# A change to a kernel

A Trainium2 kernel in Tile. Each change is traced through the code before it is run; then its result is given, and at the end why.

## The inputs

From the reference program:

~~~python
kernel_name = 'mk_seq_preln_d4_jaxref_r8_6b16f7'
~~~

The reference program's inputs, by name, type and shape:

~~~text
L0_attn_x: float32 [8, 512, 128]
L0_attn_Wq: float32 [128, 128]
L0_attn_Wk: float32 [128, 64]
L0_attn_Wv: float32 [128, 64]
L0_attn_memory: float32 [64, 64]
L0_attn_memory_norm: float32 [64]
L0_attn_memory_weight: float32 [1]
L0_ffn_gate_v: float32 [8, 128]
L0_ffn_gate_g: float32 [8]
L0_ffn_gate_b: float32 [8]
L0_ffn_w1_v: float32 [8, 512, 128]
L0_ffn_w1_g: float32 [8, 512]
L0_ffn_b1: float32 [8, 512]
L0_ffn_w2_v: float32 [8, 128, 512]
L0_ffn_w2_g: float32 [8, 128]
L0_ffn_b2: float32 [8, 128]
L1_attn_qK: float32 [128, 128]
L1_attn_qV: float32 [128, 128]
L1_attn_kK: float32 [128, 128]
L1_attn_kV: float32 [128, 128]
L1_attn_vK: float32 [128, 128]
L1_attn_vV: float32 [128, 128]
L1_attn_pK: float32 [128, 128]
L1_attn_pV: float32 [128, 128]
L1_attn_fK: float32 [512, 128]
L1_attn_fV: float32 [512, 128]
L1_ffn_Wg: float32 [128, 6]
L1_ffn_bg: float32 [6]
L1_ffn_W1: float32 [6, 128, 256]
L1_ffn_b1: float32 [6, 256]
L1_ffn_W2: float32 [6, 256, 128]
L1_ffn_b2: float32 [6, 128]
L2_attn_fw_in_w: float32 [512, 128]
L2_attn_fw_conv_w: float32 [256, 1, 4]
L2_attn_fw_conv_b: float32 [256]
L2_attn_fw_xproj_w: float32 [40, 256]
L2_attn_fw_dt_w: float32 [256, 8]
L2_attn_fw_dt_b: float32 [256]
L2_attn_fw_Alog: float32 [256, 16]
L2_attn_fw_Dp: float32 [256]
L2_attn_fw_out_w: float32 [128, 256]
L2_attn_bw_in_w: float32 [512, 128]
L2_attn_bw_conv_w: float32 [256, 1, 4]
L2_attn_bw_conv_b: float32 [256]
L2_attn_bw_xproj_w: float32 [40, 256]
L2_attn_bw_dt_w: float32 [256, 8]
L2_attn_bw_dt_b: float32 [256]
L2_attn_bw_Alog: float32 [256, 16]
L2_attn_bw_Dp: float32 [256]
L2_attn_bw_out_w: float32 [128, 256]
L2_attn_proj_w: float32 [128, 256]
L2_attn_proj_b: float32 [128]
L2_attn_ln_w: float32 [128]
L2_attn_ln_b: float32 [128]
L2_ffn_gate_W: float32 [128, 8]
L2_ffn_W1: float32 [8, 128, 64]
L2_ffn_b1: float32 [8, 64]
L2_ffn_W2: float32 [8, 64, 128]
L2_ffn_b2: float32 [8, 128]
L2_ffn_Ws1: float32 [128, 64]
L2_ffn_bs1: float32 [64]
L2_ffn_Ws2: float32 [64, 128]
L2_ffn_bs2: float32 [128]
L2_ffn_route_scale: float32 []
L3_attn_Wq: float32 [128, 128]
L3_attn_Wk: float32 [128, 128]
L3_attn_Wv: float32 [128, 128]
L3_ffn_gate_w: float32 [16, 128]
L3_ffn_expert_bias: float32 [16]
L3_ffn_w_gate: float32 [16, 128, 128]
L3_ffn_w_up: float32 [16, 128, 128]
L3_ffn_w_down: float32 [16, 128, 128]
L3_ffn_shared_gate_w: float32 [128, 128]
L3_ffn_shared_up_w: float32 [128, 128]
L3_ffn_shared_down_w: float32 [128, 128]
~~~

## The kernel

This version passes the check below. Parts that the changes do not touch are left out, as marked.

~~~python
from contextlib import ExitStack, nullcontext
import concourse.bass as bass
import concourse.tile as tile
from concourse import mybir
from concourse._compat import with_exitstack
from concourse.masks import make_identity
F32 = mybir.dt.float32
F32R = mybir.dt.float32r
BF16 = mybir.dt.bfloat16
I32 = mybir.dt.int32
AF = mybir.ActivationFunctionType
ALU = mybir.AluOpType
AX = mybir.AxisListType
PSUM = bass.MemoryType.PSUM
DRAM = bass.MemoryType.DRAM
P = 128
NB = 8
S = 512
NI = 4
D = 128
# ... lines 21 to 33 stand in the diff
        self.vp = ctx.enter_context(tc.tile_pool(name="small", bufs=2))
        self.tp = ctx.enter_context(tc.tile_pool(name="wide", bufs=NT))
        self.x = self.cp.tile([P, NB, NI, D], F32, name="xres")
        self.ident = self.cp.tile([P, P], F32, name="ident")
        make_identity(nc, self.ident)
        self.mhalf = self.cp.tile([P, 16], F32, name="mhalf")
        nc.gpsimd.memset(self.mhalf, -0.5)
        self.col = self.cp.tile(list(I["cols"].shape), F32, name="cols")
        nc.sync.dma_start(self.col, I["cols"])
        nb = I["rows"].shape[0]
        self.row = self.cp.tile([P, nb], F32, name="rows")
        nc.sync.dma_start(self.row, I["rows"].rearrange("(o n) -> o n", o=1).broadcast_to([P, nb]))
        self.cache = {}
    def at(self, t, f):
        self.todo.append((t, len(self.todo), f))
    def span(self, t0, t1, fs):
        for n, f in enumerate(fs):
            self.at(t0 + (t1 - t0) * (n + 0.5) / len(fs), f)
# ... lines 52 to 55 left out
    def nm(self, name):
        self.n += 1
        return f"{name}_{self.n}"
    def T(self, name, dtype=F32):
        return self.tp.tile([P, 512], dtype, tag="T", name=self.nm(name), bufs=NT)
    def V(self, name, shape, dtype=F32, bufs=2):
        return self.vp.tile(list(shape), dtype, tag=name, name=self.nm(name), bufs=bufs)
    def C(self, name, shape, dtype=F32):
        return self.cp.tile(list(shape), dtype, tag=name, name=self.nm(name), bufs=1)
    def ps(self, tag, name):
        return self.psum.tile([P, 512], F32, tag=tag, name=self.nm(name), bufs=PB[tag])
    def pa(self, name):
        return self.ps("a", name)
    def pb(self, name):
        return self.ps("b", name)
    def pm(self, name):
        return self.ps("m", name)
    def cols(self, name, n=None):
        a, b = COLS[name]
        return self.col[:, a:b]
# ... lines 76 to 81 stand in the diff
        self.mm(out, w[0], x[0], start, False)
        self.mm(out, w[0], x[1], False, False)
        self.mm(out, w[1], x[0], False, stop)
    def tr(self, out, in_, start=True, stop=True):
        self.nc.tensor.matmul(out, lhsT=in_, rhs=self.ident, is_transpose=True, start=start, stop=stop)
    def load(self, name, sl=None, dtype=F32):
        t = self.T(name, dtype)
        ap = self.I[name]
        ap = ap if sl is None else ap[:, sl]
        w = ap.shape[-1]
# ... lines 92 to 96 left out
    def wsplit(self, w, name):
        hi, lo = self.T(name + "h", F32R), self.T(name + "l", F32R)
        self.nc.gpsimd.tensor_copy(hi, w)
        self.nc.gpsimd.tensor_tensor(lo, w, hi.bitcast(F32), ALU.subtract)
# ... lines 101 to 107 stand in the diff
        nc = self.nc
        st = self.V("lnst", [P, NI, 6])
        mv = self.V("lnmv", [P, NI, 2])
        rs = self.V("lnrs", [P, NI])
        for i in range(NI):
            nc.vector.bn_stats(st[:, i, :], src[:, i, :])
            nc.vector.bn_aggr(mv[:, i, :], st[:, i, :])
# ... lines 115 to 120 left out
    def trp(self, h, name):
        p = self.pm(name)
        for i in range(NI):
            self.tr(p[:, i * P : (i + 1) * P], h[:, i * P : (i + 1) * P])
        return p
# ... lines 126 to 132 stand in the diff
            self.cache[key] = f()
        return self.cache[key]
def blk(t, i, w=P):
    return t[:, i * w : (i + 1) * w]
def v3(t, n):
    return t.rearrange("p (i d) -> p i d", i=n)
# ... lines 139 to 156 left out
            nc.gpsimd.memset(t[:, :, 8:9], 1.0)
class AttnUnit:
# ... lines 159 to 165 stand in the diff
        def q():
            self.msp = k.msp[hg % 2]
            self.qs, self.ks = self.ops()
            p = k.pm("qstk")
# ... lines 170 to 182 stand in the diff
        return [q, kk]
    def stage_max(self):
        k, nc = self.k, self.k.nc
        st = []
        def score(i, gs):
            n = P * (i + 1) if self.causal else S
            def f():
                ps = self.pS("s")
                for o, g in enumerate(gs):
                    k.mm(ps[:, o * n : (o + 1) * n], blk(self.rq, i), self.rk[g][:, :n])
                mx = blk(self.msp, i).rearrange("p (g c) -> p g c", c=32)[:, gs[0] : gs[-1] + 1, 24]
                if self.causal:
                    for o, g in enumerate(gs):
                        junk = k.V("junk", [P, S], BF16)
                        nc.vector.tensor_tensor_reduce(
                            junk[:, :n], ps[:, o * n : (o + 1) * n], k.maskS[:, S - n :], 1.0, -3.0e38, ALU.add, ALU.max, mx[:, o : o + 1]
                        )
                else:
                    nc.vector.tensor_reduce(mx, ps[:, : len(gs) * n].rearrange("p (g t) -> p g t", t=n), AX.X, ALU.max)
# ... lines 202 to 212 left out
    def stage_prob(self):
        k, nc = self.k, self.k.nc
        st = []
        def prob(js, g):
            def f():
                ps = self.pT("t")
                pt = k.T("pt")
                o = 0
                for j in js:
                    c0 = j * P if self.causal else 0
                    n = S - c0
                    k.mm(ps[:, o : o + n], blk(self.rk[g], j), self.rq2[:, c0:], stop=not self.causal)
                    if self.causal:
# ... lines 226 to 232 stand in the diff
                if js[0] == 0:
                    self.po = k.pm("po")
                for j in js:
                    c0 = j * P if self.causal else 0
                    for g in range(4):
# ... lines 238 to 244 stand in the diff
        for js in jss:
            for g in (2, 3, 0, 1):
                st.append(prob(js, g))
            if prev is not None:
                st.append(av(prev))
            prev = js
        st.append(av(prev))
# ... lines 252 to 260 left out
def attn_layer(k, t, U, batches, prep, units_of, post):
    at = lambda t0, t1, fs: k.span(t + U * t0, t + U * t1, fs)
    for b in range(batches):
# ... lines 264 to 267 left out
        for hg, un in enumerate(units):
            u = 4 * b + hg
            at(u - 0.6, u - 0.5, un.stage_stack())
            mx = un.stage_max()
# ... lines 272 to 276 left out
def l0a(k, t, batches, U=15.0):
    nc = k.nc
    d0 = {}
    def setup():
        k.once("attn", lambda: attn_consts(k))
        w = k.load("l0_w")
# ... lines 283 to 289 stand in the diff
        d0["w"], d0["1-w"] = w1, w1m
    k.at(t - 4 * U, setup)
    st8 = {}
    def prep(b):
        x = k.x[:, b]
        d = st8[b] = {}
        def f0():
            d["hT"] = k.transposed(k.ln(x, "h"), "hT")
        def f1():
            p = k.pm("pq")
            k.mm(p, d0["wq"], d["hT"])
            d["q"] = k.split(p, "q")
            t, e, a, sg = k.T("et"), k.T("ee"), k.T("ea"), k.T("sg")
# ... lines 303 to 310 stand in the diff
            nc.gpsimd.tensor_scalar(a, a, -0.5, 2.0, ALU.mult, ALU.add)
            nc.gpsimd.tensor_tensor(e, e, a, ALU.mult)
            nc.gpsimd.tensor_tensor(e, e, t, ALU.mult)
            nc.gpsimd.tensor_tensor(sg, sg, e, ALU.add)
        def f2():
# ... lines 316 to 322 stand in the diff
            p = k.pm("pv")
            for i in range(NI):
                k.mm(blk(p, i, 64), blk(d["hT"], i), d0["wv"])
            for i in range(NI):
                nc.vector.tensor_copy(k.vx[b % 2][i][:, :8, :8], blk(p, i, 64).rearrange("p (h d) -> p h d", h=8))
        def f4():
            pn, pn3 = k.pm("pn"), k.pm("pn")
# ... lines 330 to 349 left out
        def f(i):
            def g():
                p, rr = attn_out(k, units, i)
                nc.vector.tensor_scalar(rr, rr, d0["1-w"], None, ALU.mult)
                t = k.V("t", [P, 16, 8])
                nc.vector.tensor_tensor(t, p[:, :, :8], rr.unsqueeze(2).broadcast_to([P, 16, 8]), ALU.mult)
                nc.gpsimd.tensor_tensor(x[:, i], x[:, i], t.rearrange("p h d -> p (h d)"), ALU.add)
            return g
# ... lines 358 to 364 left out
def topk_mask(k, sc, E, K, out=None):
    nc = k.nc
    mx = k.V(f"mx{K}", [P, NI, 8])
# ... lines 368 to 380 left out
def l0f(k, t, batches, done, Q=8.0, setup_at=0.0):
    nc, tc = k.nc, k.tc
    d0 = {"last": []}
    groups = [list(range(g, min(g + NG, batches))) for g in range(0, batches, NG)]
    def setup0():
        d0["w1"] = k.vp.tile([P, 8 * 512], F32, tag="big", name="l0f_w1", bufs=2)
        d0["w2"] = k.vp.tile([P, 8 * 512], F32, tag="big", name="l0f_w2", bufs=2)
# ... lines 388 to 415 left out
    def wscale(ss, g, out):
        n = ss.shape[1]
        nc.gpsimd.tensor_tensor(ss, ss, k.cols("half")[:, :n], ALU.pow)
# ... lines 419 to 421 left out
    def setup1(e):
        def f():
# ... lines 424 to 435 stand in the diff
        nc.vector.tensor_copy(d0["sb"][:, :, 0:4], d0["ss1"].rearrange("p (e c) -> p e c", c=4))
        nc.vector.tensor_copy(d0["sb"][:, :, 4:8], k.cols("b1").rearrange("p (e c) -> p e c", c=4))
        wscale(d0["ss2"], k.cols("g2T"), d0["ss2"])
    def setup4(e):
        def f():
# ... lines 441 to 447 stand in the diff
    def gate(g, b):
        x = k.x[:, b]
        d = d0[b] = {}
        def f():
# ... lines 452 to 456 left out
            hT = k.transposed(d["h"], "hT")
            pg = k.pm("pg")
            for i in range(NI):
                k.mm(pg[:, i * 8 : i * 8 + 8], blk(hT, i), d0["gw"])
            lg = k.V("lg", [P, NI, 8])
            nc.vector.tensor_tensor(lg, v3(pg[:, :32], NI), k.rows("gb").unsqueeze(1).broadcast_to([P, NI, 8]), ALU.add)
# ... lines 463 to 469 stand in the diff
            j = b - groups[g][0]
            topk_mask(k, lg, 8, 2, out=d0["mk", g].rearrange("p e i -> p i e")[:, NI * j : NI * (j + 1), :])
# ... lines 472 to 500 left out
            nc.vector.tensor_copy(d0["slot", g], sl)
# ... lines 502 to 511 left out
        def f():
            j = b - groups[g][0]
            for i in range(NI):
                for c in range(2):
                    o = nc.gpsimd.indirect_dma_start(
                        out=d0["hs", g],
                        out_offset=bass.IndirectOffsetOnAxis(ap=d0["slot", g][:, NI * j + i, c : c + 1], axis=0),
                        in_=blk(d0[b]["h"], i),
                        in_offset=None,
                    )
                    for q in d0["sc", g]:
                        tc.declare_no_dep(o.ins, q.ins.name, reason="two tokens' rows differ")
                    d0["sc", g].append(o)
        return f
    def quad(g, q):
        d = {}
        def f0():
# ... lines 529 to 533 left out
        def f2(j):
            def f():
# ... lines 536 to 544 left out
                w1, sb = k.T("w1t"), k.V("sbt", [P, 8])
                nc.vector.tensor_copy(w1, d0["w1"][:, bass.ds(ev * 512, 512)])
                nc.vector.tensor_copy(sb, d0["sb"].rearrange("p e c -> p (e c)")[:, bass.ds(ev * 8, 8)])
# ... lines 548 to 554 stand in the diff
                last.append((v.ins, m.ins))
            return f
        def f3():
            nc.sync.dma_start(d0["ys", g][q * 512 : (q + 1) * 512].rearrange("(j p) d -> p j d", p=P), v3(d["ys"], 4))
        return f0, [f1] + [f2(j) for j in range(4)] + [f3]
    def combine(g, b):
        x = k.x[:, b]
        def f():
            j = b - groups[g][0]
            for c in range(2):
                y = k.T("yg")
                for i in range(NI):
                    nc.gpsimd.indirect_dma_start(
                        out=blk(y, i),
                        out_offset=None,
                        in_=d0["ys", g],
                        in_offset=bass.IndirectOffsetOnAxis(ap=d0["slot", g][:, NI * j + i, c : c + 1], axis=0),
                    )
                nc.vector.tensor_tensor(x, x, v3(y, NI), ALU.add)
# ... lines 574 to 591 left out
def softmax_rows(k, ps, nset, width):
    nc = k.nc
    sc = 128 ** -0.5
    mx = k.V(f"smx{nset}", [P, nset])
    sm = k.V(f"ssm{nset}", [P, nset])
    v = ps.rearrange("p (k n) -> p k n", n=width)
    nc.vector.tensor_reduce(mx, v, AX.X, ALU.max)
    nc.vector.tensor_scalar(mx, mx, -sc, None, ALU.mult)
# ... lines 600 to 606 stand in the diff
    nc = k.nc
    d0 = {}
# ... lines 609 to 617 left out
    def prep(b):
        x = k.x[:, b]
        d = st8[b] = {}
        def f0():
# ... lines 622 to 624 left out
        def f1(i):
            def f():
                ps = k.pm("ps")
                k.mm(ps[:, :384], blk(d["hT"], i), d0["k3"])
                pr, sm = softmax_rows(k, ps[:, :384], 3, P)
                pn = k.T("pn")
                nc.gpsimd.tensor_tensor(v3(pn[:, :384], 3), v3(pr[:, :384], 3), sm.unsqueeze(2).broadcast_to([P, 3, P]), ALU.mult)
                d["pr"].append(pn)
            return f
        def pT(q):
            p = k.pm("pp")
# ... lines 636 to 642 stand in the diff
                t = pT(q)
                p = k.pm("c")
                k.mm(p, d0[w], t)
                d[key] = k.split(p, key)
            return f
        def f3():
            t = pT(2)
# ... lines 650 to 659 left out
    def post(b, units):
        x = k.x[:, b]
        d = {}
        def g0(i):
            def f():
                if i == 0:
                    d["o"] = k.T("o")
                p, rr = attn_out(k, units, i)
                nc.vector.tensor_tensor(
                    blk(d["o"], i).rearrange("p (h d) -> p h d", h=16), p[:, :, :8], rr.unsqueeze(2).broadcast_to([P, 16, 8]), ALU.mult
                )
            return f
        def g1():
            oT = k.transposed(d["o"], "oT")
            ps = k.pm("pso")
# ... lines 675 to 677 left out
        def g2():
            pr, sm = d["p"]
# ... lines 680 to 687 left out
        def g3(i):
            def f():
                xin = v3(st8[b]["xin"], NI)
                ps = k.pm("pf")
                k.mm(ps, blk(d["h2T"], i), d0["fk"])
                pr, sm = softmax_rows(k, ps, 1, S)
                fT = k.transposed(pr, "fT")
                pf = k.pm("pfo")
                for c in range(4):
                    k.mm(pf[:, :D], blk(fT, c), blk(d0["fv"], c), start=(c == 0), stop=(c == 3))
                nc.vector.scalar_tensor_tensor(xin[:, i], pf[:, :D], sm, xin[:, i], ALU.mult, ALU.add)
                nc.gpsimd.tensor_tensor(x[:, i], x[:, i], xin[:, i], ALU.add)
# ... lines 700 to 702 left out
def l1f_setup(k, t):
    d0 = {}
    def f():
        d0["w1"] = [k.wsplit(w, "w1") for w in k.load_all("l1f_w1")]
        d0["w2"] = k.load_all("l1f_w2")
        d0["s"] = k.load("l1f_s")
    k.at(t, f)
    return d0
def l1f(k, b, d0):
    nc = k.nc
    x = k.x[:, b]
    d = {}
# ... lines 715 to 721 stand in the diff
        pg = k.pm("pg")
        for i in range(NI):
            k.mm(pg[:, i * 6 : i * 6 + 6], blk(hT, i), d0["s"][:, 0:6])
        lg = k.V("lg", [P, NI, 8])
        nc.vector.memset(lg[:, :, 6:], -2.9e38)
        nc.vector.tensor_tensor(lg[:, :, :6], v3(pg[:, :24], NI), k.rows("bg").unsqueeze(1).broadcast_to([P, NI, 6]), ALU.add)
# ... lines 728 to 734 stand in the diff
        nc.vector.reciprocal(sm, sm)
        nc.vector.tensor_tensor(cb, cb, sm.unsqueeze(2).broadcast_to([P, NI, 8]), ALU.mult)
    def f2():
        p = k.pm("cTp")
# ... lines 739 to 745 stand in the diff
        nc.vector.tensor_tensor(x, x, v3(pb, NI), ALU.add)
    def f3(e):
        def f():
            hh = []
            for c in range(2):
                ph = k.pa("ph")
                n = 2 * e + c
# ... lines 753 to 759 stand in the diff
                    n = 2 * e + c
                    k.mm(blk(py, i), blk(hh[c], i), blk(d0["w2"][n // 4], n % 4), start=(c == 0), stop=(c == 1))
            for i in range(NI):
                nc.vector.scalar_tensor_tensor(x[:, i], blk(py, i), d["cb"][:, i, e : e + 1], x[:, i], ALU.mult, ALU.add)
        return f
    return [f0, f1, f2], [f3(e) for e in range(6)]
def l2a_setup(k, t):
    nc = k.nc
    d0 = {}
    def f0():
# ... lines 770 to 777 left out
        for dr in range(2):
            for tt in range(2):
                cw = k.T("cw")
                nc.sync.dma_start(cw, k.I["l2_cw"][dr, tt].rearrange("(o n) -> o n", o=1).broadcast_to([P, 512]))
                wi = w[0][:, dr * 256 : (dr + 1) * 256]
                nc.gpsimd.tensor_tensor(cw.rearrange("p (t c) -> p t c", t=2), cw.rearrange("p (t c) -> p t c", t=2), wi.unsqueeze(1).broadcast_to([P, 2, 256]), ALU.mult)
# ... lines 784 to 790 stand in the diff
            nc.vector.tensor_scalar(blk(dg, q), k.ident, k.cols("dp")[:, q : q + 1], None, ALU.mult)
        w = k.load_all("l2_wo")
        p = k.pm("wf")
# ... lines 794 to 800 stand in the diff
    k.at(t + 10, f1)
    return d0
# ... lines 803 to 816 stand in the diff
    x = k.x[:, b]
    d = {}
# ... lines 819 to 852 stand in the diff
            pd = k.pm("pd")
# ... lines 854 to 862 stand in the diff
    def delta(dr, hf):
        def f():
            pt = k.pm("pt")
            k.mm(pt, blk(d0["dt"], 2 * dr + hf), d["xd", dr])
            q = 2 * dr + hf
            r = d["dl", dr, hf] = softplus(k, pt, k.cols("db")[:, q : q + 1])
            du = d["du", dr, hf] = k.T("du")
            nc.gpsimd.tensor_tensor(du, r, d["u", dr, hf], ALU.mult)
        return f
    def state(dr, n):
        def f():
            if n == 0:
                d["y", dr] = yv = [k.pa("y") for _ in range(2)]
                for hf in range(2):
                    for i in range(NI):
                        o = (i % 2) * 256 + hf * P
                        k.mm(yv[i // 2][:, o : o + P], blk(d["u", dr, hf], i), blk(d0["dg"], 2 * dr + hf), start=(hf == 0 and i % 2 == 0), stop=False)
            yv = d["y", dr]
            pb = k.pb("pb")
            k.mm(pb, blk(d0["sel"], n), d["bc", dr])
# ... lines 883 to 894 stand in the diff
                nc.vector.tensor_tensor_scan(rv(h), rv(da), rv(db), 0.0, ALU.mult, ALU.add)
                hc = k.T("hc")
                nc.gpsimd.tensor_tensor(hc, h, cs, ALU.mult)
                last = n == 15 and hf == 1
                for i in range(NI):
                    o = (i % 2) * 256 + hf * P
                    k.tr(yv[i // 2][:, o : o + P], blk(hc, i), start=False, stop=last and i % 2 == 1)
        return f
    def gated(dr):
        def f():
            yz = []
            for q in range(2):
                yz.append(k.T("yz"))
                nc.vector.tensor_tensor(yz[q], d["y", dr][q], d["z", dr, q], ALU.mult)
            for hf in range(2):
                p = k.pm("yTp")
# ... lines 911 to 917 stand in the diff
        for i in range(NI):
            for dr in range(2):
                for hf in range(2):
                    k.mm(blk(po, i), blk(d["yT", dr, hf], i), blk(d0["wf"], 2 * dr + hf), start=(dr + hf == 0), stop=False)
            k.mm(blk(po, i), blk(d["hT"], i), d0["ph"], start=False)
        o = k.T("o")
        nc.vector.tensor_tensor(v3(o, NI), v3(po, NI), k.rows("pb").unsqueeze(1).broadcast_to([P, NI, D]), ALU.add)
        hn = v3(k.ln(v3(o, NI), "hn"), NI)
# ... lines 926 to 934 stand in the diff
    def f():
        w = k.load_all("l2f_w")
        d0["w1"] = k.wsplit(w[0], "w1")
        d0["w2"] = w[1]
        d0["ws1"] = [t[:, :P] for t in k.wsplit(w[2], "ws1")]
        d0["ws2"], d0["b2"], d0["wg"] = blk(w[2], 1), blk(w[2], 2), w[2][:, 384:392]
        d0["es"] = k.load("c_es", dtype=F32R)
        d0["cb"] = [k.T("cb") for _ in range(2)]
        for t in d0["cb"]:
            nc.gpsimd.memset(t, 0.0)
            nc.gpsimd.memset(v3(t, NI)[:, :, 8:9], 1.0)
            nc.gpsimd.memset(v3(t, NI)[:, :, 24:25], 1.0)
    k.at(t, f)
    return d0
def l2f(k, b, d0):
    nc = k.nc
    x = k.x[:, b]
    d = {}
# ... lines 953 to 966 stand in the diff
        nc.vector.tensor_tensor(mk, sc, mk, ALU.mult)
        sm = k.V("sm", [P, NI])
        nc.vector.tensor_reduce(sm, mk, AX.X, ALU.add)
        nc.vector.reciprocal(sm, sm)
        for o in (0, 16):
            nc.vector.tensor_tensor(cb[:, :, o : o + 8], mk, sm.unsqueeze(2).broadcast_to([P, NI, 8]), ALU.mult)
# ... lines 973 to 979 stand in the diff
        def f():
            ph = k.pa("ph")
# ... lines 982 to 994 stand in the diff
        for i in range(NI):
            for c in range(5):
                k.mm(blk(py, i), blk(d["hh", c], i), blk(d0["w2"], c) if c < 4 else d0["ws2"], start=(c == 0), stop=False)
            k.mm(blk(py, i), blk(d["cT"].bitcast(F32), i), d0["b2"], start=False)
        nc.vector.tensor_tensor(x, x, v3(py, NI), ALU.add)
    return [f0, f1, f2] + [f3(c) for c in range(5)] + [f4]
def l3a(k, t, batches, done, R=5.0):
    assert batches == NB
    nc = k.nc
    d0, d = {}, {}
# ... lines 1005 to 1009 left out
    k.at(min(done(0), t) - 20, setup)
    def prep(b):
        def f():
            hT = k.transposed(k.ln(k.x[:, b], "h"), "hT")
# ... lines 1014 to 1020 stand in the diff
            d["k", b] = k.T("k")
            nc.vector.tensor_copy(d["k", b], pk)
            pv = k.pm("pv")
# ... lines 1024 to 1030 stand in the diff
        def f():
            ps = [k.pa("ps") if n % 2 else k.pb("ps") for q in range(2)]
            for b in range(NB):
                k.mm(blk(ps[b // 4], b % 4), blk(d["k", b], j), blk(d["q", b], i))
            pv = [v3(t, 4) for t in ps]
            m2 = k.V("m2", [P, 2, P])
            for q in range(2):
                nc.vector.tensor_reduce(m2[:, q], pv[q].rearrange("p b s -> p s b"), AX.X, ALU.max)
            nc.vector.tensor_tensor(m2[:, 0], m2[:, 0], m2[:, 1], ALU.max)
            a = [k.T("att") for q in range(2)]
            av = [v3(t, 4) for t in a]
# ... lines 1042 to 1048 stand in the diff
            for q in range(2):
                nc.gpsimd.tensor_tensor(av[q], av[q], sm[:, 0].unsqueeze(1).broadcast_to([P, 4, P]), ALU.mult)
# ... lines 1051 to 1054 left out
    def outs(b):
        def f():
            po = k.pm("po")
            for i in range(NI):
                for j in range(NI):
                    l = blk(d["a", i, j][b // 4], b % 4) if j <= i else d0["c"]
                    k.mm(blk(po, i), l, blk(d["v", b], j), start=(j == 0), stop=(j == NI - 1))
            nc.vector.tensor_tensor(k.x[:, b], k.x[:, b], v3(po, NI), ALU.add)
# ... lines 1063 to 1070 left out
def l3f_setup(k, t):
    d0 = {}
    def load(key, n):
        def f():
            w = k.load("l3f_" + key, slice(n * 512, (n + 1) * 512))
            d0.setdefault(key, []).append(w if key == "wd" else k.wsplit(w, key))
        return f
    def f0():
        d0["gw"] = k.load("l3f_gw")[:, :16]
    k.at(t, f0)
    k.span(t, t + 60, [load(key, n) for n in range(5) for key in ("wg", "wu", "wd")])
    return d0
def l3f(k, b, d0):
    nc = k.nc
    x = k.x[:, b]
    d = {}
# ... lines 1087 to 1100 stand in the diff
        nc.vector.tensor_tensor(cb, sc, mk, ALU.mult)
        sm = k.V("sm", [P, NI])
        nc.vector.tensor_reduce(sm, cb, AX.X, ALU.add)
        nc.vector.reciprocal(sm, sm)
        nc.vector.tensor_scalar(sm, sm, 2.826, None, ALU.mult)
        nc.vector.tensor_tensor(cb, cb, sm.unsqueeze(2).broadcast_to([P, NI, 16]), ALU.mult)
    def f2(e):
        def f():
            p1, p2 = k.pa("p1"), k.pb("p2")
# ... lines 1110 to 1116 stand in the diff
                k.mm(blk(py, i), blk(hh, i), blk(d0["wd"][e // 4], e % 4))
            if e < 16:
                for i in range(NI):
                    nc.vector.scalar_tensor_tensor(x[:, i], blk(py, i), d["cb"][:, i, e : e + 1], x[:, i], ALU.mult, ALU.add)
            else:
                nc.vector.tensor_tensor(x, x, v3(py, NI), ALU.add)
# ... lines 1123 to 1127 left out
    return l0f(k, t, batches, done, setup_at=done(0) - 95)
def run_l1a(k, t, batches, done):
    return l1a(k, t, batches)
def run_l1f(k, t, batches, done, R=22.0):
    d0 = l1f_setup(k, t - 60)
    tb = [max(t + R * b, done(b) + 12) for b in range(batches)]
    for b in range(batches):
        pre, ex = l1f(k, b, d0)
# ... lines 1136 to 1155 stand in the diff
    tb = [max(t + R * b, done(b) + 12) for b in range(batches)]
    for b in range(batches):
        k.span(tb[b] - 10, tb[b] + R, l2f(k, b, d0))
    return lambda b: tb[b] + R
def run_l3a(k, t, batches, done):
    return l3a(k, t, batches, done)
def run_l3f(k, t, batches, done, R=40.0):
    d0 = l3f_setup(k, t - 80)
    tb = [max(t + R * b, done(b) + 10) for b in range(batches)]
    for b in range(batches):
        pre, ex = l3f(k, b, d0)
# ... lines 1167 to 1169 left out
LAYERS = {"l0a": run_l0a, "l0f": run_l0f, "l1a": run_l1a, "l1f": run_l1f, "l2a": run_l2a, "l2f": run_l2f, "l3a": run_l3a, "l3f": run_l3f}
@with_exitstack
def tile_layers(ctx: ExitStack, tc: tile.TileContext, I: dict, out: bass.AP, layers=tuple(LAYERS), batches=NB):
# ... lines 1173 to 1177 left out
    done = lambda b: 0.0
    t = 0.0
    for name in layers:
        done = LAYERS[name](k, t, batches, done)
# ... lines 1182 to 1197 left out
def layouts(inp):
# ... lines 1199 to 1228 left out
    st = np.zeros((128, 32, 128), f)
# ... lines 1230 to 1244 left out
    cols = {
# ... lines 1246 to 1268 left out
    rows = {
# ... lines 1270 to 1285 left out
    w1, w2 = g("L0_ffn_w1_v"), g("L0_ffn_w2_v")
# ... lines 1287 to 1301 left out
    for dr in ("fw", "bw"):
        xp = M(dr, "xproj_w")
        st = np.zeros((256, 128), f)
# ... lines 1305 to 1347 left out
~~~

## The check

Each version is built for the chip and then run in the instruction-level simulator with its race detector on. The run must end, and the outputs must be finite and agree with the reference within bounds. A version can fail by a data race, a semaphore race, a deadlock, NaN or inf, wrong values, a read of memory that it has not written, or a refusal by the build. The simulator fills memory that was never written with NaN and refuses most reads of bytes that still belong to an earlier tile. Tile gives a tile its slot at its first write; tiles of one tag take their slots in the order in which the code first writes them, while other ready work may be reordered; a deadlock over slots is found when the kernel is built.

## Change 1, to the kernel above

~~~diff
--- before.py
+++ after.py
@@ -21,13 +21,14 @@
 NEG = -1.0e30
 EPS = 1e-5
 NT = 61
-PB = {"a": 3, "b": 2, "m": 3}
+PB = {"a": 2, "b": 3, "m": 3}
 class Kern:
     def __init__(self, ctx, tc, I):
         self.tc, self.nc, self.I = tc, tc.nc, I
         nc = self.nc
         self.todo = []
         self.n = 0
+        self.pin = False
         self.cp = ctx.enter_context(tc.tile_pool(name="const", bufs=1))
         self.psum = ctx.enter_context(tc.tile_pool(name="psum", bufs=1, space=PSUM))
         self.dram = ctx.enter_context(tc.tile_pool(name="dram", bufs=1, space=DRAM))
@@ -76,6 +77,20 @@
     def rows(self, name):
         a, b = ROWS[name]
         return self.row[:, a:b]
+    def act(self, *a, **kw):
+        i = self.nc.scalar.activation(*a, **kw)
+        if self.pin:
+            self.tc.keep_in_program_order(i)
+    def copy(self, out, in_):
+        i = self.nc.scalar.copy(out, in_)
+        if self.pin:
+            self.tc.keep_in_program_order(i)
+    def table(self, name):
+        i = self.nc.scalar.preload_act_table_set(name)
+        if self.pin:
+            self.tc.keep_in_program_order(i)
+    def pinned(self, on):
+        self.pin = on
     def mm(self, out, lhsT, rhs, start=True, stop=True):
         return self.nc.tensor.matmul(out, lhsT=lhsT, rhs=rhs, start=start, stop=stop)
     def mm3(self, out, w, x, start=True, stop=True):
@@ -101,7 +116,7 @@
         return hi, lo
     def split(self, p, name):
         hi, lo = self.T(name + "h", F32R), self.T(name + "l", F32R)
-        self.nc.scalar.copy(hi, p)
+        self.copy(hi, p)
         self.nc.vector.tensor_tensor(lo, p, hi.bitcast(F32), ALU.subtract)
         return hi, lo
     def ln(self, src, name):
@@ -126,7 +141,7 @@
     def transposed(self, h, name):
         p = self.trp(h, name)
         o = self.T(name)
-        self.nc.scalar.copy(o, p)
+        self.copy(o, p)
         return o
     def once(self, key, f):
         if key not in self.cache:
@@ -159,7 +174,7 @@
     def __init__(self, k, hg, ops, vx, kvof, causal, scale):
         self.k, self.hg, self.causal, self.scale = k, hg, causal, scale
         self.ops, self.vx, self.kvof = ops, vx, kvof
-        self.pS, self.pT = (k.pb, k.pa) if causal else (k.pa, k.pb)
+        self.pS, self.pT = (k.pa, k.pb) if causal else (k.pb, k.pa)
         self.pts = {}
     def stage_stack(self):
         k, nc, hg = self.k, self.k.nc, self.hg
@@ -170,13 +185,13 @@
             for n, (sel, t) in enumerate(self.qs):
                 k.mm(p, sel[:, hg, :], t, start=(n == 0), stop=(n == len(self.qs) - 1))
             self.rq = k.T("rq", F32R)
-            nc.scalar.copy(self.rq, p)
+            k.copy(self.rq, p)
         def kk():
             p = k.pm("kstk")
             for n, (sel, t) in enumerate(self.ks):
                 k.mm(p, sel[:, hg, :], t, start=(n == 0), stop=(n == len(self.ks) - 1))
             rk = k.T("rk")
-            nc.scalar.activation(rk.bitcast(F32R), p, AF.Identity, bias=k.cols("kone"))
+            k.act(rk.bitcast(F32R), p, AF.Identity, bias=k.cols("kone"))
             self.rk = [k.T("rk4", F32R) for g in range(4)]
             for g in range(4):
                 nc.gpsimd.tensor_scalar(self.rk[g], rk, k.cols("gmask")[:, g : g + 1], 0.0, ALU.mult, ALU.add)
@@ -226,7 +241,7 @@
                         k.mm(ps[:, o : o + P], k.identb, k.maskTb, start=False)
                     self.pts[j, g] = pt[:, o : o + n]
                     o += n
-                nc.scalar.activation(pt[:, :o], ps[:, :o], AF.Exp, scale=self.scale)
+                k.act(pt[:, :o], ps[:, :o], AF.Exp, scale=self.scale)
             return f
         def av(js):
             def f():
@@ -238,7 +253,7 @@
                         k.mm(self.po[32 * g : 32 * g + 32, c0:], self.vx[j][:, self.kvof(4 * self.hg + g), :], self.pts[j, g], start=(j == 0), stop=(j == NI - 1))
                 if js[-1] == NI - 1:
                     self.ot = k.T("ot")
-                    nc.scalar.copy(self.ot, self.po)
+                    k.copy(self.ot, self.po)
             return f
         jss = ((0,), (1,), (2, 3)) if self.causal else ((0,), (1,), (2,), (3,))
         prev = None
@@ -283,7 +298,7 @@
         d0["wq"], d0["wk2"], d0["wv"], d0["mem"] = w[:, :128], w[:, 128:256], w[:, 256:320], w[:, 320:450]
         w1 = k.C("l0_w1", [P, 1])
         w1m = k.C("l0_w1m", [P, 1])
-        nc.scalar.activation(w1, k.rows("mw"), AF.Exp, scale=-1.0)
+        k.act(w1, k.rows("mw"), AF.Exp, scale=-1.0)
         nc.vector.tensor_scalar(w1, w1, 1.0, None, ALU.add)
         nc.vector.reciprocal(w1, w1)
         nc.vector.tensor_scalar(w1m, w1, -1.0, 1.0, ALU.mult, ALU.add)
@@ -303,8 +318,8 @@
             d["sg"] = sg
             nc.vector.tensor_scalar(t, p, 0.0, None, ALU.min)
             nc.vector.tensor_scalar(sg, p, 0.0, None, ALU.max)
-            nc.scalar.activation(e, t, AF.Exp)
-            nc.scalar.activation(t, t, AF.Tanh, scale=0.5)
+            k.act(e, t, AF.Exp)
+            k.act(t, t, AF.Tanh, scale=0.5)
             nc.gpsimd.tensor_scalar(e, e, 1.0, 1.0, ALU.mult, ALU.add)
             nc.gpsimd.tensor_scalar(a, t, -1.0, 1.0, ALU.mult, ALU.add)
             nc.gpsimd.tensor_tensor(a, a, e, ALU.mult)
@@ -316,7 +331,7 @@
             p = k.pm("pk")
             k.mm(p, d0["wk2"], d["hT"])
             hi = k.T("khi", F32R)
-            nc.scalar.copy(hi, p)
+            k.copy(hi, p)
             d["k"] = k.T("kst", F32R)
             nc.vector.scalar_tensor_tensor(d["k"], hi.bitcast(F32), k.cols("lomask"), p, ALU.mult, ALU.add)
         def f3():
@@ -424,12 +439,12 @@
             w = k.load("l0f_w1n", slice(e * 512, (e + 1) * 512))
             j = k.T("junk")
             for c in range(4):
-                nc.scalar.activation(blk(j, c), blk(w, c), AF.Square, accum_out=d0["ss1"][:, 4 * e + c : 4 * e + c + 1])
+                k.act(blk(j, c), blk(w, c), AF.Square, accum_out=d0["ss1"][:, 4 * e + c : 4 * e + c + 1])
         return f
     def setup2(e):
         def f():
             w = d0["w2n", e] = k.load("l0f_w2n", slice(e * 512, (e + 1) * 512))
-            nc.scalar.activation(k.T("junk"), w, AF.Square, accum_out=d0["ss2"][:, e : e + 1])
+            k.act(k.T("junk"), w, AF.Square, accum_out=d0["ss2"][:, e : e + 1])
         return f
     def setup3():
         wscale(d0["ss1"], k.cols("g1"), d0["ss1"])
@@ -441,7 +456,7 @@
             w = d0["w2n", e]
             nc.vector.tensor_scalar(w, w, d0["ss2"][:, e : e + 1], None, ALU.mult)
             p = k.trp(w, "w2T")
-            nc.scalar.copy(d0["w2"][:, e * 512 : (e + 1) * 512], p)
+            k.copy(d0["w2"][:, e * 512 : (e + 1) * 512], p)
         return f
     k.at(setup_at, setup0)
     k.span(setup_at + 1, setup_at + 100, [f(e) for e in range(8) for f in (setup1, setup2)] + [setup3] + [setup4(e) for e in range(8)])
@@ -463,7 +478,7 @@
             mxl = k.V("mxl", [P, NI])
             nc.vector.tensor_reduce(mxl, lg, AX.X, ALU.max)
             nc.vector.tensor_tensor(lg, lg, mxl.unsqueeze(2).broadcast_to([P, NI, 8]), ALU.subtract)
-            nc.scalar.activation(lg, lg, AF.Exp)
+            k.act(lg, lg, AF.Exp)
             nc.vector.tensor_reduce(mxl, lg, AX.X, ALU.add)
             nc.vector.reciprocal(mxl, mxl)
             nc.vector.tensor_tensor(lg, lg, mxl.unsqueeze(2).broadcast_to([P, NI, 8]), ALU.mult)
@@ -548,7 +563,7 @@
                 ph, hh = k.pa("ph"), k.T("hh")
                 for c in range(4):
                     k.mm(blk(ph, c), blk(w1, c), blk(d["xT"], j))
-                    nc.scalar.activation(blk(hh, c), blk(ph, c), AF.Silu, bias=sb[:, 4 + c : 5 + c], scale=sb[:, c : c + 1])
+                    k.act(blk(hh, c), blk(ph, c), AF.Silu, bias=sb[:, 4 + c : 5 + c], scale=sb[:, c : c + 1])
                 for c in range(4):
                     m = k.mm(blk(d["py"], j), blk(hh, c), d0["w2"][:, bass.ds(ep * 512 + c * P, P)], start=(c == 0), stop=(c == 3))
                 v = nc.vector.tensor_tensor(blk(d["ys"], j), blk(d["py"], j), d0["b2"][:, bass.ds(ev * P, P)], ALU.add)
@@ -600,7 +615,7 @@
     pr = k.T("spr")
     pv = pr[:, : nset * width].rearrange("p (k n) -> p k n", n=width)
     for q in range(nset):
-        nc.scalar.activation(pv[:, q, :], v[:, q, :], AF.Exp, bias=mx[:, q : q + 1], scale=sc, accum_out=sm[:, q : q + 1])
+        k.act(pv[:, q, :], v[:, q, :], AF.Exp, bias=mx[:, q : q + 1], scale=sc, accum_out=sm[:, q : q + 1])
     nc.vector.reciprocal(sm, sm)
     return pr, sm
 def l1a(k, t, batches, U=20.0):
@@ -636,7 +651,7 @@
             for i in range(NI):
                 k.tr(blk(p, i), blk(d["pr"][i], q))
             t = k.T("pT")
-            nc.scalar.copy(t, p)
+            k.copy(t, p)
             return t
         def f2(q, w, key):
             def f():
@@ -715,7 +730,7 @@
     def f0():
         p = k.trp(k.ln(x, "h"), "hTp")
         d["hT"] = k.T("hT")
-        nc.scalar.copy(d["hT"], p)
+        k.copy(d["hT"], p)
         d["hs"] = k.split(p, "hs")
     def f1():
         hT = d["hT"]
@@ -728,7 +743,7 @@
         mk, mx = topk_mask(k, lg, 8, 2)
         cb = d["cb"] = k.V("cb", [P, NI, 8])
         nc.vector.tensor_tensor(cb, lg, mx[:, :, 0:1].broadcast_to([P, NI, 8]), ALU.subtract)
-        nc.scalar.activation(cb, cb, AF.Exp)
+        k.act(cb, cb, AF.Exp)
         nc.vector.tensor_tensor(cb, cb, mk, ALU.mult)
         sm = k.V("sm", [P, NI])
         nc.vector.tensor_reduce(sm, cb, AX.X, ALU.add)
@@ -739,7 +754,7 @@
         for i in range(NI):
             k.tr(p[:8, i * P : (i + 1) * P], d["cb"][:, i, :])
         cT = k.T("cT")
-        nc.scalar.copy(cT[:8, :], p[:8, :])
+        k.copy(cT[:8, :], p[:8, :])
         pb = k.pm("pb2")
         for i in range(NI):
             k.mm(blk(pb, i), cT[:6, i * P : (i + 1) * P], d0["s"][:6, 128:256])
@@ -753,7 +768,7 @@
                 w = d0["w1"][n // 4]
                 k.mm3(ph, (blk(w[0], n % 4), blk(w[1], n % 4)), d["hs"])
                 hh.append(k.T("hh"))
-                nc.scalar.activation(hh[c], ph, AF.Gelu, bias=k.cols("l1f_b1")[:, n : n + 1])
+                k.act(hh[c], ph, AF.Gelu, bias=k.cols("l1f_b1")[:, n : n + 1])
             py = k.pb("py")
             for i in range(NI):
                 for c in range(2):
@@ -784,7 +799,7 @@
                 d0["wc"].append(k.wsplit(cw, "wc"))
     def f1():
         A = d0["A"] = k.C("l2_A", [P, 64])
-        nc.scalar.activation(A, k.cols("al"), AF.Exp)
+        k.act(A, k.cols("al"), AF.Exp)
         nc.vector.tensor_scalar(A, A, -1.0, -3.0e36, ALU.mult, ALU.max)
         dg = d0["dg"] = k.T("dg")
         for q in range(4):
@@ -794,7 +809,7 @@
         for q in range(4):
             k.mm(blk(p, q), blk(w[0], q), blk(w[1], q // 2))
         d0["wf"] = k.T("wf")
-        nc.scalar.copy(d0["wf"], p)
+        k.copy(d0["wf"], p)
         d0["ph"] = k.C("l2_ph", [P, P])
         nc.vector.tensor_tensor(d0["ph"], blk(w[1], 0), blk(w[1], 1), ALU.add)
     k.at(t, f0)
@@ -803,14 +818,14 @@
 def softplus(k, pd, bias):
     nc = k.nc
     e, l, r, w = k.T("spe"), k.T("spl"), k.T("spr"), k.T("spw")
-    nc.scalar.activation(e, pd, AF.Abs, bias=bias)
-    nc.scalar.activation(e, e, AF.Exp, scale=-1.0)
-    nc.scalar.activation(r, pd, AF.Relu, bias=bias)
-    nc.scalar.activation(l, e, AF.Ln, bias=1.0)
+    k.act(e, pd, AF.Abs, bias=bias)
+    k.act(r, pd, AF.Relu, bias=bias)
+    k.act(e, e, AF.Exp, scale=-1.0)
+    k.act(l, e, AF.Ln, bias=1.0)
     nc.vector.tensor_scalar(w, e, 1.0, -1.0, ALU.add, ALU.add)
     nc.gpsimd.tensor_tensor(l, l, w, ALU.subtract)
     nc.vector.scalar_tensor_tensor(l, l, 0.0, e, ALU.min, ALU.add)
-    nc.gpsimd.tensor_tensor(r, r, l, ALU.add)
+    nc.vector.tensor_tensor(r, r, l, ALU.add)
     return r
 def l2a(k, b, d0):
     nc = k.nc
@@ -819,34 +834,39 @@
     def f0():
         p = k.trp(k.ln(x, "h"), "hTp")
         d["hT"] = k.T("hT")
-        nc.scalar.copy(d["hT"], p)
+        k.copy(d["hT"], p)
         d["hp"] = [k.V("hp" + q, [P, S + 8], F32R) for q in "hl"]
         for t in d["hp"]:
             nc.gpsimd.memset(t[:, :4].bitcast(F32), 0.0)
             nc.gpsimd.memset(t[:, S + 4 :].bitcast(F32), 0.0)
         hi, lo = d["hs"] = [t[:, 4 : S + 4] for t in d["hp"]]
-        nc.scalar.copy(hi, p)
+        k.copy(hi, p)
         nc.vector.tensor_tensor(lo, p, hi.bitcast(F32), ALU.subtract)
     def conv(dr, hf):
         def f():
-            px = k.pm("px")
+            px = d["px", dr, hf] = k.pm("px")
             for tt in range(4):
                 o = 1 + tt if dr == 0 else 7 - tt
                 w = [q.rearrange("p (t c) -> p t c", t=2)[:, tt % 2, hf * P : (hf + 1) * P] for q in d0["wc"][2 * dr + tt // 2]]
                 k.mm3(px, w, [t[:, o : o + S] for t in d["hp"]], start=(tt == 0), stop=(tt == 3))
-            u = d["u", dr, hf] = k.T("u")
-            q = 2 * dr + hf
-            nc.scalar.activation(u, px, AF.Silu, bias=k.cols("cb")[:, q : q + 1])
         return f
     def zz(dr, q):
         def f():
-            pz = k.pm("pz")
+            pz = d["pz", dr, q] = k.pm("pz")
             wz = [t[:, dr * 256 : (dr + 1) * 256] for t in d0["wz"]]
             for j in range(2):
                 h = [blk(t, 2 * q + j) for t in d["hs"]]
                 k.mm3(blk(pz, j, 256), h, wz)
-            z = d["z", dr, q] = k.T("z")
-            nc.scalar.activation(z, pz, AF.Silu)
+        return f
+    def silus(*what):
+        def f():
+            for c, dr, j in what:
+                t = d[c, dr, j] = k.T(c)
+                if c == "u":
+                    k.act(t, d["px", dr, j], AF.Silu, bias=k.cols("cb")[:, 2 * dr + j : 2 * dr + j + 1])
+                else:
+                    k.act(t, d["pz", dr, j], AF.Silu)
+            k.table("natural_log_exp_and_others")
         return f
     def xproj(dr):
         def f():
@@ -854,9 +874,9 @@
             for hf in range(2):
                 k.mm(pd, blk(d0["xp"], 2 * dr + hf), d["u", dr, hf], start=(hf == 0), stop=(hf == 1))
             bh = k.T("bh", F32R)
-            nc.scalar.copy(bh, pd)
+            k.copy(bh, pd)
             xd = d["xd", dr] = k.T("xd")
-            nc.scalar.copy(xd, pd)
+            k.copy(xd, pd)
             bc = d["bc", dr] = k.T("bc", F32R)
             nc.vector.scalar_tensor_tensor(bc, bh.bitcast(F32), k.cols("bcm"), pd, ALU.mult, ALU.add)
         return f
@@ -883,12 +903,12 @@
             pc = k.pm("pc")
             k.mm(pc, blk(d0["sel"], 16 + n), d["bc", dr])
             cs = k.T("cs")
-            nc.scalar.copy(cs, pc)
+            k.copy(cs, pc)
             for hf in range(2):
                 rv = (lambda t: t) if dr == 0 else (lambda t: t[:, ::-1])
                 da = k.T("da")
                 q = (2 * dr + hf) * 16 + n
-                nc.scalar.activation(da, d["dl", dr, hf], AF.Exp, scale=d0["A"][:, q : q + 1])
+                k.act(da, d["dl", dr, hf], AF.Exp, scale=d0["A"][:, q : q + 1])
                 db = k.T("db")
                 nc.vector.tensor_tensor(db, d["du", dr, hf], pb, ALU.mult)
                 h = k.T("hst")
@@ -911,7 +931,7 @@
                 for i in range(NI):
                     k.tr(blk(p, i), yz[i // 2][:, (i % 2) * 256 + hf * P : (i % 2) * 256 + (hf + 1) * P])
                 yT = d["yT", dr, hf] = k.T("yT")
-                nc.scalar.copy(yT, p)
+                k.copy(yT, p)
         return f
     def out():
         po = k.pm("po")
@@ -926,9 +946,14 @@
         nc.gpsimd.tensor_tensor(hn, hn, k.rows("lw").unsqueeze(1).broadcast_to([P, NI, D]), ALU.mult)
         nc.gpsimd.tensor_tensor(hn, hn, k.rows("lb").unsqueeze(1).broadcast_to([P, NI, D]), ALU.add)
         nc.gpsimd.tensor_tensor(x, x, hn, ALU.add)
-    pre0 = [f0, conv(0, 0), conv(0, 1), zz(0, 0), zz(0, 1), xproj(0), delta(0, 0), delta(0, 1)]
-    pre1 = [conv(1, 0), conv(1, 1), zz(1, 0), zz(1, 1), xproj(1), delta(1, 0), delta(1, 1)]
-    return pre0, pre1, [state(0, n) for n in range(16)], [state(1, n) for n in range(16)], gated(0), gated(1), out
+    pre = [
+        (0, f0), (5, conv(0, 0)), (8, conv(0, 1)), (11, zz(0, 0)), (18, silus(("u", 0, 0), ("u", 0, 1), ("z", 0, 0))),
+        (19, xproj(0)), (24, delta(0, 0)), (28, delta(0, 1)),
+        (38, conv(1, 0)), (41, conv(1, 1)), (44, zz(0, 1)), (51, silus(("u", 1, 0), ("u", 1, 1), ("z", 0, 1))),
+        (52, xproj(1)), (57, delta(1, 0)), (61, delta(1, 1)),
+        (72, zz(1, 0)), (74, zz(1, 1)), (79, silus(("z", 1, 0), ("z", 1, 1))),
+    ]
+    return pre, [state(dr, n) for dr in range(2) for n in range(16)], [gated(0), gated(1)], out
 def l2f_setup(k, t):
     nc = k.nc
     d0 = {}
@@ -953,14 +978,14 @@
     def f0():
         p = k.trp(k.ln(x, "h"), "hTp")
         d["hT"] = k.T("hT")
-        nc.scalar.copy(d["hT"], p)
+        k.copy(d["hT"], p)
         d["hs"] = k.split(p, "hs")
     def f1():
         pg = k.pm("pg")
         for i in range(NI):
             k.mm(pg[:, i * 8 : i * 8 + 8], blk(d["hT"], i), d0["wg"])
         sc = k.V("lg", [P, NI, 8])
-        nc.scalar.activation(sc, v3(pg[:, :32], NI), AF.Sigmoid)
+        k.act(sc, v3(pg[:, :32], NI), AF.Sigmoid)
         nc.vector.tensor_scalar(sc, sc, k.rows("rs"), None, ALU.mult)
         mk, _ = topk_mask(k, sc, 8, 2)
         cb = v3(d0["cb"][b % 2], NI)
@@ -973,7 +998,7 @@
     def f2():
         p = k.trp(d0["cb"][b % 2], "cTp")
         hi = k.T("cTh", F32R)
-        nc.scalar.copy(hi, p)
+        k.copy(hi, p)
         d["cT"] = k.T("cT", F32R)
         nc.vector.scalar_tensor_tensor(d["cT"], hi.bitcast(F32), k.cols("esm"), p, ALU.mult, ALU.add)
     def f3(c):
@@ -982,13 +1007,13 @@
             hh = d["hh", c] = k.T("hh")
             if c < 4:
                 k.mm3(ph, [blk(t, c) for t in d0["w1"]], d["hs"])
-                nc.scalar.activation(hh, ph, AF.Gelu, bias=k.cols("l2f_b1")[:, c : c + 1])
+                k.act(hh, ph, AF.Gelu, bias=k.cols("l2f_b1")[:, c : c + 1])
                 pc = k.pb("pc")
                 k.mm(pc, blk(d0["es"], c), d["cT"])
                 nc.vector.tensor_tensor(hh, hh, pc, ALU.mult)
             else:
                 k.mm3(ph, d0["ws1"], d["hs"])
-                nc.scalar.activation(hh, ph, AF.Gelu, bias=k.cols("bs1"))
+                k.act(hh, ph, AF.Gelu, bias=k.cols("bs1"))
         return f
     def f4():
         py = k.pm("py")
@@ -1014,7 +1039,7 @@
             pq = k.pm("pq")
             k.mm(pq, d0["wq"], hT)
             d["q", b] = k.T("q")
-            nc.scalar.copy(d["q", b], pq)
+            k.copy(d["q", b], pq)
             pk = k.pm("pk")
             for j in range(NI):
                 k.mm(blk(pk, j), hT[:, j::4], d0["wk"])
@@ -1024,7 +1049,7 @@
             for i in range(NI):
                 k.mm(blk(pv, i), blk(hT, i), d0["wv"])
             d["v", b] = k.T("v")
-            nc.scalar.copy(d["v", b], pv)
+            k.copy(d["v", b], pv)
         return f
     def block(i, j, n):
         sc = 128 ** -0.5
@@ -1042,7 +1067,7 @@
             sm = k.V("s2", [P, 2, P])
             for q in range(2):
                 nc.vector.tensor_tensor(av[q], pv[q], m2[:, 0].unsqueeze(1).broadcast_to([P, 4, P]), ALU.subtract)
-                nc.scalar.activation(a[q], a[q], AF.Exp, scale=sc)
+                k.act(a[q], a[q], AF.Exp, scale=sc)
                 nc.vector.tensor_reduce(sm[:, q], av[q].rearrange("p b s -> p s b"), AX.X, ALU.add)
             nc.vector.tensor_tensor(sm[:, 0], sm[:, 0], sm[:, 1], ALU.add)
             nc.vector.reciprocal(sm[:, 0], sm[:, 0])
@@ -1087,14 +1112,14 @@
     def f0():
         p = k.trp(k.ln(x, "h"), "hTp")
         d["hT"] = k.T("hT")
-        nc.scalar.copy(d["hT"], p)
+        k.copy(d["hT"], p)
         d["hs"] = k.split(p, "hs")
     def f1():
         pg = k.pm("pg")
         for i in range(NI):
             k.mm(pg[:, i * 16 : i * 16 + 16], blk(d["hT"], i), d0["gw"])
         sc, se = k.V("sc16", [P, NI, 16]), k.V("se16", [P, NI, 16])
-        nc.scalar.activation(sc, v3(pg[:, :64], NI), AF.Sigmoid)
+        k.act(sc, v3(pg[:, :64], NI), AF.Sigmoid)
         nc.vector.tensor_tensor(se, sc, k.rows("eb").unsqueeze(1).broadcast_to([P, NI, 16]), ALU.add)
         mk, _ = topk_mask(k, se, 16, 8)
         cb = d["cb"] = k.V("cb16", [P, NI, 16])
@@ -1110,7 +1135,7 @@
             k.mm3(p1, [blk(t, e % 4) for t in d0["wg"][e // 4]], d["hs"])
             k.mm3(p2, [blk(t, e % 4) for t in d0["wu"][e // 4]], d["hs"])
             hh = k.T("hh")
-            nc.scalar.activation(hh, p1, AF.Silu)
+            k.act(hh, p1, AF.Silu)
             nc.vector.tensor_tensor(hh, hh, p2, ALU.mult)
             py = k.pm("py")
             for i in range(NI):
@@ -1136,20 +1161,20 @@
         k.span(tb[b] - 10, tb[b], pre)
         k.span(tb[b], tb[b] + R, ex)
     return lambda b: tb[b] + R
-def run_l2a(k, t, batches, done, R=100.0):
-    d0 = l2a_setup(k, t - 60)
+def run_l2a(k, t, batches, done, R=98.0):
+    d0 = l2a_setup(k, t - 160)
     tb = [max(t + R * b, done(b) + 20) for b in range(batches)]
-    H = R / 2
+    k.at(tb[0] - 96, lambda: k.pinned(True))
     for b in range(batches):
-        pre0, pre1, st0, st1, g0, g1, out = l2a(k, b, d0)
+        pre, st, gated, out = l2a(k, b, d0)
         u = tb[b]
-        k.span(u - 0.9 * H, u - 2, pre0)
-        k.span(u + 0.1 * H, u + H - 2, pre1)
-        k.span(u, u + H, st0)
-        k.span(u + H, u + R, st1)
-        k.at(u + H + 4, g0)
-        k.at(u + R + 4, g1)
+        for dt, f in pre:
+            k.at(u - 95 + dt, f)
+        k.span(u, u + R, st)
+        k.at(u + R / 2 + 0.5, gated[0])
+        k.at(u + R + 0.5, gated[1])
         k.at(u + R + 8, out)
+    k.at(tb[-1] + R + 9, lambda: k.pinned(False))
     return lambda b: tb[b] + R + 12
 def run_l2f(k, t, batches, done, R=20.0):
     d0 = l2f_setup(k, t - 60)
~~~

### Trace

1. The hunks, in order.
 - `PB` goes from a 3, b 2, m 3 to a 2, b 3, m 3, still eight banks. `self.pin` is added.
 - `act`, `copy`, `table` and `pinned` are added. The first three issue a ScalarE instruction and, when `pin` is set, call `tc.keep_in_program_order(i)`.
 - `split`, `transposed`, the attention code, and l0a, l0f, l1a, l1f, l2f, l3a, l3f now go through `k.act`/`k.copy` with unchanged operands.
 - `AttnUnit` swaps `pS` and `pT` between tags "a" and "b".
 - `softplus` issues Relu before Exp, and its last add moves from gpsimd to vector.
 - l2a: `conv` and `zz` only fill PSUM tiles of tag "m" and keep them in `d`. The new `silus` reads two or three of them later into T tiles and then loads a table.
 - l2a's schedule: `pre` has explicit offsets from `u - 95`, states span `u`..`u + R` with R = 98, and the gated stages move.
 - `run_l2a`: setup moves to `t - 160`, and pinning is on from `tb[0] - 96` to `tb[-1] + R + 9`.

2. Wrappers. Does any call lose an operand? `act` forwards `*a, **kw`, so `bias`, `scale` and `accum_out` arrive; `copy` takes out and in. None of the changed call sites uses a return value. Closed.

3. Swap of `pS`/`pT`. Causal units had scores in "b" (2 banks) and probabilities in "a" (3); now scores are in "a" (2) and probabilities in "b" (3). The non-causal case mirrors this. The bank counts per role are unchanged.

4. `softplus`. `e` = Abs, `r` = Relu from `pd`, then Exp in place on `e`, then Ln into `l`. Relu does not touch `e`, so the values hold. The final add has three SBUF tiles on vector, which is legal.

5. "a" banks under l2a. `y` takes both banks at state(dr, 0) and frees them at `gated(dr)`. The 32 states fall at u + 98·(n + 0.5)/32: state(0,15) at u + 47.47, gated(0) at u + 49.5, state(1,0) at u + 50.53, state(1,15) at u + 96.47, gated(1) at u + 98.5, and the next batch's first state at u + 99.53. Each release is emitted before the next pair is written, so two banks suffice inside l2a. Whether another layer's `pa` falls inside that window depends on the left-out line that sets `t`; it is not guessed.

6. Batch spacing. The old code emitted `f0`, which reads x, near u − 42 and passed after l1f, whose last write of x is emitted about 2 before `done(b)`. So `t + R*b` must already exceed `done(b) + 20`, and `tb[b] = t + 98*b` here. Consecutive batches are 98 apart.

7. "m" banks, batch 1's prep against batch 0's states. Let v = tb[0], so tb[1] − 95 = v + 3. Then `conv(0, 0)` is at v + 8, `conv(0, 1)` at v + 11, `zz(0, 0)` at v + 14, and `silus(("u", 0, 0), ("u", 0, 1), ("z", 0, 0))` at v + 21. Each of the first three executes `k.pm(...)` and writes it with `mm3`. Their only reader is the activation in `silus`. From v + 14 to v + 21 all three banks of tag "m" are therefore held.

8. Is any other `pm` emitted in that window? States of batch 0 fall at v + 1.53 + 3.0625·n: n = 4 at 13.78, n = 5 at 16.84, n = 6 at 19.91, n = 7 at 22.97. `state(0, 5)` and `state(0, 6)` lie inside. Each runs `pc = k.pm("pc")` and `k.mm(pc, ...)`, a fourth live tile on three slots. In the old code `conv` read its own px at once with Silu, so a bank always came back from code emitted earlier.

9. Can the wait resolve by reordering `silus` ahead of the state? The write of `pc` needs a bank, so a Silu from `silus` must run first. That Silu writes `t = d[c, dr, j] = k.T(c)`, a T tile. State(0, 5) emits `cs = k.T("cs")` with `k.copy(cs, pc)` before it. Tiles of tag "T" are first written in code order, so u(0,0) cannot be first written before `cs`, even with T slots free. `cs` reads `pc`. The chain is pc → release of px(0,0) → Silu into u → cs first → pc. That is a cycle.

10. Pinning gives a second closure of the same cycle. At this time `pin` is set, so `k.copy(cs, pc)` and the `k.act` in `silus` are both kept in program order on ScalarE, the copy first. Even leaving the T order aside, the Silu that frees the bank stands behind the copy that needs it.

11. Could a bank come free some other way? The other tiles before pz, such as `f0`'s `hTp` and the earlier `pc` of state(0, 4), are older and release before. They leave exactly three slots for px, px, pz, and those release only through `silus`. Tag "m" has `bufs=PB["m"]` = 3. The Trainium skill gives eight banks per partition, and 2 + 3 + 3 uses them all.

12. Remaining windows. `conv(1, 0)`, `conv(1, 1)`, `zz(0, 1)` at v + 41, 44, 47 with `silus` at v + 54 also enclose states, among them state(0, 15) at v + 47.47 and state(1, 0) at v + 50.53, which need `pc`, and `gated(0)` at v + 49.5 needs `yTp`, also "m". The same cycle recurs. The last group holds only `zz(1, 0)` and `zz(1, 1)`, two banks, which leaves one for `pc`.

13. Forecast. The operand changes, the swap and the "a" sequence inside l2a close. The three "m" tiles carried across batch 0's states do not: three banks are held, a fourth tile is emitted before their reader, and both the T order and the pin forbid the reader from going ahead. This holds on every schedule for consecutive l2a batches and is found when slots are assigned at build, ahead of any numerical fault. A deadlock is expected.

Verdict before the run: it deadlocks (chance of passing: 6 in 100).

### Result

The version deadlocked.

~~~text
DeadlockException: Deadlock detected!
Tile hph_6498_21829 (needed by I-21831, InstMemset from kernel.py::840) is waiting for a slot of tag 'hph' of pool 'small' (bufs=2); all of that tag's slots are held by hph_5811_19440, hph_6074_20599.
Tile hpl_6499_21830 (needed by I-21833, InstMemset from kernel.py::840) is waiting for a slot of tag 'hpl' of pool 'small' (bufs=2); all of that tag's slots are held by hpl_5812_19441, hpl_6075_20600.
Tile lnmv_6493_21805 (needed by I-21808, InstBNStatsAggregate from kernel.py::129) is waiting for a slot of tag 'lnmv' of pool 'small' (bufs=2); all of that tag's slots are held by lnmv_5994_20245, lnmv_6069_20575.
Tile pg_5939_20029 (needed by I-20030, InstMatmult from kernel.py::95) is waiting for a slot of tag 'm' of pool 'psum' (bufs=3); all of that tag's slots are held by px_5913_19892, px_5919_19930, pz_5933_19997.
Tile ph_5961_20112 (needed by I-20113, InstMatmult from kernel.py::95) is waiting for a slot of tag 'a' of pool 'psum' (bufs=2); all of that tag's slots are held by ph_5946_20058, ph_5948_20064.
If the tiles on a line above must be live at the same time, raise bufs= for their tag or give some of them another tag.
  line 1369, in kernel: with _tile.TileContext(nc) as tc:
~~~

## Trying a fix

Step 7 found the held slots: the `m` line lists px_5913, px_5919 and pz_5933 on all three. The waiter differs from step 8's `pc`: it is pg_5939, likely `l1f`'s `f1`, since `ph` waits on tag 'a'. That `pg` is emitted after `zz(0, 0)` and before `silus`, whose Silus alone free the banks. Pinned, they stand on ScalarE behind `f1`'s `k.act(cb, cb, AF.Exp)`, which needs `pg`. The `hph`, `hpl` and `lnmv` lines have bufs=2 and belong to later work. The slip is the gaps between the offsets in `pre`. A repair must let no other `m` tile come between a group's fills and its reader; equal offsets do so, keep the Silus grouped and add no T tile. The other two groups need the same.

~~~diff
--- before.py
+++ after.py
@@ -948,9 +948,9 @@
         nc.gpsimd.tensor_tensor(x, x, hn, ALU.add)
     pre = [
-        (0, f0), (5, conv(0, 0)), (8, conv(0, 1)), (11, zz(0, 0)), (18, silus(("u", 0, 0), ("u", 0, 1), ("z", 0, 0))),
+        (0, f0), (18, conv(0, 0)), (18, conv(0, 1)), (18, zz(0, 0)), (18, silus(("u", 0, 0), ("u", 0, 1), ("z", 0, 0))),
         (19, xproj(0)), (24, delta(0, 0)), (28, delta(0, 1)),
-        (38, conv(1, 0)), (41, conv(1, 1)), (44, zz(0, 1)), (51, silus(("u", 1, 0), ("u", 1, 1), ("z", 0, 1))),
+        (51, conv(1, 0)), (51, conv(1, 1)), (51, zz(0, 1)), (51, silus(("u", 1, 0), ("u", 1, 1), ("z", 0, 1))),
         (52, xproj(1)), (57, delta(1, 0)), (61, delta(1, 1)),
-        (72, zz(1, 0)), (74, zz(1, 1)), (79, silus(("z", 1, 0), ("z", 1, 1))),
+        (79, zz(1, 0)), (79, zz(1, 1)), (79, silus(("z", 1, 0), ("z", 1, 1))),
     ]
     return pre, [state(dr, n) for dr in range(2) for n in range(16)], [gated(0), gated(1)], out
~~~

Entries of one group now share a time and have consecutive numbers from `at`, so, with the likely sort, nothing is emitted between fills and Silus. Three `m` tiles fit three banks, and each bank's release stands earlier in the code. T tiles and their order are unchanged among one batch's own stages. Remaining risks are the two `a` banks if `l2f` overlaps the `y` pair, 61 T slots, and a `po` held across a group. They look smaller than the mended fault. Chance of passing: 77 in 100.

The patched version passed the check.

The run confirms that the three groups at equal offsets build and pass together (not run on a chip); no line was tested alone. The patch cures the fault and keeps the grouped Silus, giving up the fills spread ahead of them. "The other two groups need the same" is unproven: the third holds two of three slots. "A repair must" is too strong: copying each tile out at once is another way. `l1f`'s `f1` and the sort stayed guesses at left-out lines. "After `zz(0, 0)`" names the wrong group: from hph_5811 to px_5913 the name count rises by 102, and the tiles of `l2a` and of `l1f`'s spans are far too few for that by offset 5 but enough by offset 38. The held tiles are therefore likely those of `conv(1, 0)`, `conv(1, 1)` and `zz(0, 1)`.

## Why change 1 failed

The deciding rule comes from the code and the message: a PSUM tile whose reader is pinned behind an instruction that needs that tile's slot is never released. Before the change `conv` and `zz` each issued their own Silu straight after the fill, so a slot came back from code already emitted, whatever another layer put between two tasks.

On a chip. The build stops while the instructions are being ordered, so no program exists and nothing reaches a chip.

The trace in hindsight. Steps 7, 10 and 11 hold the mechanism: three "m" slots whose reader is pinned behind a fourth tile's use.

The place was wrong. Step 13, "carried across batch 0's states", names batch 1's `pre` against `pc`. The message names `pg`, and its px and pz are numbered below `hph_6074_20599`, so batch 0's `pre` blocks first, and by the count above likely in its second group, not in step 7's first. Step 8 asked about other `pm` tiles but counted only `l2a`'s.

Recounted, its times hold: 13.78, 16.84, 19.91, 22.97, and 47.47, 49.5, 50.53 in step 12. That later cycle follows from the code, but the message does not show it. In the patched version each group's fills and Silus share one time, so no state falls between them and `pc` can stay on "m".

Step 6 infers spacing from the left-out `t`. Step 5's doubt about other layers' `pa` is not settled by the "a" line, which shows only `ph` tiles; the pass shows no deadlock there in the patched version.

To carry over. When a change separates the filling of PSUM tiles from their reader in a timed schedule, and either pins that reader's engine to program order or has the reader write a tile of a tag that the tasks in between also write, list every task of every overlapping layer emitted in between that takes the same tag, starting with the first batch. If the carried tiles fill the tag and one of those tasks feeds an instruction that either order puts before the reader, the slots cannot come back.
